# A change to a kernel

A Trainium2 kernel in raw Bass. Each change is traced through the code before it is run; then its result is given, and at the end why.

## The inputs

The reference program's inputs, by name, type and shape:

~~~text
r_dense_x: float32 [2048, 128]
ids: int32 [2048, 26]
tbl_0: float32 [12500, 128]
tbl_1: float32 [1250, 128]
tbl_2: float32 [12500, 128]
tbl_3: float32 [125000, 128]
tbl_4: float32 [12500, 128]
tbl_5: float32 [12500, 128]
tbl_6: float32 [1000, 128]
tbl_7: float32 [12500, 128]
tbl_8: float32 [1000, 128]
tbl_9: float32 [1250, 128]
tbl_10: float32 [12500, 128]
tbl_11: float32 [1000, 128]
tbl_12: float32 [1000, 128]
tbl_13: float32 [1000, 128]
tbl_14: float32 [1000, 128]
tbl_15: float32 [1250, 128]
tbl_16: float32 [1250, 128]
tbl_17: float32 [1250, 128]
tbl_18: float32 [1250, 128]
tbl_19: float32 [1250, 128]
tbl_20: float32 [1250, 128]
tbl_21: float32 [1000, 128]
tbl_22: float32 [1000, 128]
tbl_23: float32 [1250, 128]
tbl_24: float32 [1000, 128]
tbl_25: float32 [1000, 128]
W_top1: float32 [479, 512]
b_top1: float32 [512]
W_top2: float32 [512, 256]
b_top2: float32 [256]
W_top3: float32 [256, 1]
~~~

## The kernel

This version passes the check below.

~~~python
from contextlib import ExitStack
import numpy as np
import concourse.bass as bass
from concourse import mybir
from concourse.alu_op_type import AluOpType as ALU
ACT = mybir.ActivationFunctionType
F32 = mybir.dt.float32
F32R = mybir.dt.float32r
I32 = mybir.dt.int32
P = 128
B = 2048
D = 128
F = 26
TILES = B // P
CT = 2
CHUNKS = TILES // CT
CS = CT * P
Q = 32
QUADS = P // Q
ONE_HOT = [6, 8, 11, 12, 13, 14, 21, 22]
GATHERED = [f for f in range(F) if f not in ONE_HOT]
NO, NG = len(ONE_HOT), len(GATHERED)
ROWS = 1000
KT = 8
RP = ROWS // KT
DENSE = 26
ORDER = GATHERED + [DENSE] + ONE_HOT
NF = F + 1
NROW = NG + 1
GROUP = 4
GROUPS = [list(range(g, min(g + GROUP, NROW))) for g in range(0, NROW, GROUP)]
NGR = len(GROUPS)
GS = NF - 1
PK = (NF - 1) // 2
PAIRS = PK * NF
ZT = [(s, min(P, PAIRS - s)) for s in range(0, PAIRS, P)]
H1, H2 = 512, 256
T1, T2 = H1 // P, H2 // P
OH_RING = 16
UNITS = NO * KT
TR_USES = NO + CT * NGR
RAWS = 4
PARTS = 16
assert UNITS % OH_RING == 0 and PAIRS == NF * (NF - 1) // 2
def build(nc, t_, out):
    ctx = ExitStack()
    with ctx:
        def sb(name, shape, dt=F32):
            return ctx.enter_context(nc.sbuf_tensor(name, shape, dt))
        def pb(name, shape):
            return ctx.enter_context(nc.psum_tensor(name, shape, F32))
        def sem(name):
            return ctx.enter_context(nc.semaphore(name))
        gather_ids = [sb(f"gather_ids{t}", [P, F], I32) for t in range(CT)]
        rows = [sb(f"rows{t}", [P, NROW, D]) for t in range(CT)]
        xt = [sb(f"xt{t}", [P, P, NF]) for t in range(CT)]
        dense_t = [sb(f"dense_t{t}", [P, P]) for t in range(CT)]
        onehot_ids = sb("onehot_ids", [P, NO, CS], I32)
        ids_from = sb("ids_from", [P, NO, CS])
        onehot = sb("onehot", [P, OH_RING, CS], F32R)
        raw = [sb(f"raw{i}", [P, KT, D]) for i in range(RAWS)]
        table = sb("table", [P, NO, 2, KT, D], F32R)
        first_i = sb("first_i", [P, 1], I32)
        first = sb("first", [P, 1])
        ident = sb("ident", [P, P])
        lower = sb("lower", [P, PK, PK])
        zs = sb("zs", [P, GS, Q])
        packed = sb("packed", [P, PK, NF])
        zt = sb("zt", [P, len(ZT), P])
        h1 = sb("h1", [P, T1, P])
        h2 = sb("h2", [P, T2, P])
        w1 = sb("w1", [P, len(ZT) + 1, H1])
        w2 = sb("w2", [P, T1, H2])
        cols = sb("cols", [P, T1 + T2 + T2])
        y = sb("y", [P, TILES])
        ps_tr = [pb(f"ps_tr{i}", [P, 512]) for i in range(2)]
        ps_gram = [pb(f"ps_gram{t}", [P, Q, Q]) for t in range(CT)]
        ps_zt = pb("ps_zt", [P, 512])
        ps_mlp = pb("ps_mlp", [P, 512])
        ps_y = ps_zt[:, len(ZT) * P:len(ZT) * P + 1]
        s_gids = [sem(f"s_gids{t}") for t in range(CT)]
        s_oids = sem("s_oids")
        s_from = sem("s_from")
        s_dense = [sem(f"s_dense{t}") for t in range(CT)]
        s_rows = [[sem(f"s_rows{t}_{g}") for g in range(NGR)] for t in range(CT)]
        s_raw = [sem(f"s_raw{i}") for i in range(RAWS)]
        s_w = sem("s_w")
        s_cols = sem("s_cols")
        s_out = sem("s_out")
        s_ident = sem("s_ident")
        s_const = sem("s_const")
        s_first = sem("s_first")
        s_high = sem("s_high")
        s_low = sem("s_low")
        s_unit = sem("s_unit")
        s_unit_used = sem("s_unit_used")
        s_tr = sem("s_tr")
        s_evac = sem("s_evac")
        s_gram = sem("s_gram")
        s_zero = sem("s_zero")
        s_zs = sem("s_zs")
        s_pack1 = sem("s_pack1")
        s_packed = sem("s_packed")
        s_ztps = sem("s_ztps")
        s_zt = sem("s_zt")
        s_h1ps = sem("s_h1ps")
        s_h1 = sem("s_h1")
        s_h2ps = sem("s_h2ps")
        s_h2 = sem("s_h2")
        s_yps = sem("s_yps")
        s_y = sem("s_y")
        s_carrier = {e: sem(f"s_carrier_{e}") for e in ("dve", "pool", "sp")}
        dense_v = t_["r_dense_x"].rearrange("(p t) d -> p t d", t=TILES)
        ids_v = t_["ids"].rearrange("(p t) f -> p t f", t=TILES)
        def use_of_table(c, j):
            return j if isinstance(c, int) and c == 0 else (c * TR_USES) + (NGR + j)
        def use_of_group(c, t, g):
            return NO + g if t == 0 else (c * TR_USES) + (NO + t * NGR + g)
        def table_bank(c, j):
            return ps_tr[use_of_table(0 if isinstance(c, int) and c == 0 else 2, j) % 2]
        def group_bank(t, g):
            return ps_tr[use_of_group(0, t, g) % 2]
        groups = [f"T{g}" for g in range(NGR)]
        rest = " ".join(groups[4:])
        AFTER_LOOKUP = f"Z T0 3 L1 T1 4 T2 L2 2 T3 L3 3 {rest} 4".split()
        AFTER_GRAM = f"2 T0 2 T1 3 Z 1 T2 2 L1 T3 3 L2 {rest} 2 L3 1".split()
        LAST = f"T0 T1 Z T2 L1 T3 L2 L3 {rest}".split()
        def schedule(t, mlp, turn):
            order = AFTER_GRAM if t else AFTER_LOOKUP
            return [w for w in order if w.isdigit() or (turn if w[0] == "T" else mlp)]
        def tile_of(c, t, what):
            if what[0] == "T":
                return c, t + 1, int(what[1:])
            return (c, t - 1) if t > 0 else (c - 1, CT - 1)
        def row_copies(c, t, g):
            return ((c + t // CT) + 1) * (16 * len([r for r in GROUPS[g] if r < NG]))
        block = ctx.enter_context(nc.Block())
        @block.sync
        def _(sp):
            def load_gather_ids(c, t):
                sp.dma_start(gather_ids[t][:, :], ids_v[:, bass.ds(c * CT + t, 1), :].rearrange("p o f -> p (o f)")
                             ).then_inc(s_gids[t], 16)
            def load_dense(c, t):
                sp.dma_start(rows[t][:, NG, :], dense_v[:, bass.ds(c * CT + t, 1), :].rearrange("p o d -> p (o d)")
                             ).then_inc(s_dense[t], 16)
            def load_onehot_ids(c):
                sp.dma_start(onehot_ids[:, :, :].rearrange("p a s -> p (a s)"),
                             t_["ids_onehot"][bass.ds(c, 1), :].to_broadcast([P, NO * CS])).then_inc(s_oids, 16)
            def ahead(c):
                for t in range(CT):
                    for g in range(NGR):
                        n = len([r for r in GROUPS[g] if r < NG])
                        if n:
                            sp.wait_ge(s_rows[t][g], (c + 1) * (16 * n))
                            sp.sem_inc(s_carrier["sp"], 1)
                    load_gather_ids(c + 1, t)
                    if t == 0:
                        sp.wait_ge(s_from, c + 1)
                        sp.sem_inc(s_carrier["sp"], 1)
                        load_onehot_ids(c + 1)
                    sp.wait_ge(s_tr, (c * CT + (t + 1)) * NGR)
                    sp.sem_inc(s_carrier["sp"], 1)
                    load_dense(c + 1, t)
            for t in range(CT):
                load_gather_ids(0, t)
            for j, f in enumerate(ONE_HOT):
                if j >= RAWS:
                    sp.wait_ge(s_low, j - RAWS + 1)
                sp.dma_start(raw[j % RAWS][0:RP, :, :], t_[f"tbl_{f}"].rearrange("(p k) d -> p k d", k=KT)
                             ).then_inc(s_raw[j % RAWS], 16)
                if j == 0:
                    load_onehot_ids(0)
                    sp.dma_start(cols[:, :], t_["cols"]).then_inc(s_cols, 16)
            for t in range(CT):
                load_dense(0, t)
            full = sum(n == P for _, n in ZT)
            sp.dma_start(w1[:, 0:full, :], t_["w1"][0:full * P, :].rearrange("(k p) n -> p k n", p=P)).then_inc(s_w, 16)
            sp.dma_start(w1[0:ZT[-1][1], full, :], t_["w1"][full * P:PAIRS, :]).then_inc(s_w, 16)
            sp.dma_start(w1[:, len(ZT), :], t_["w1"][PAIRS:PAIRS + D, :]).then_inc(s_w, 16)
            sp.dma_start(w2[:, :, :], t_["W_top2"].rearrange("(k p) n -> p k n", p=P)).then_inc(s_w, 16)
            ahead(0)
            with sp.Fori(1, CHUNKS - 1) as c:
                ahead(c)
            sp.wait_ge(s_y, TILES)
            sp.dma_start(out.rearrange("(p t) o -> p (t o)", t=TILES), y[:, :]).then_inc(s_out, 16)
            sp.wait_ge(s_out, 16)
        @block.gpsimd
        def _(pool):
            def gather(c):
                for t in range(CT):
                    pool.wait_ge(s_gids[t], (c + 1) * 16)
                    if not isinstance(c, int) or c > 0:
                        pool.wait_ge(s_tr, ((c - 1) * CT + (t + 1)) * NGR)
                    pool.sem_inc(s_carrier["pool"], 1)
                    for r, f in enumerate(GATHERED):
                        pool.indirect_dma_start(
                            rows[t][:, r, :], None, t_[f"tbl_{f}"],
                            bass.IndirectOffsetOnAxis(ap=gather_ids[t][:, f:f + 1], axis=0)
                        ).then_inc(s_rows[t][r // GROUP], 16)
            pool.iota(first_i[:, :], pattern=[[0, 1]], base=0, channel_multiplier=-KT).then_inc(s_const, 1)
            pool.memset(ident[:, :], 0.0).then_inc(s_ident, 1)
            pool.memset(lower[:, :, :], 1.0).then_inc(s_const, 1)
            pool.wait_ge(s_ident, 1)
            pool.affine_select(out=ident[:, :], in_=ident[:, :], compare_op=ALU.not_equal, fill=1.0,
                               base=0, pattern=[[-1, P]], channel_multiplier=1).then_inc(s_ident, 1)
            pool.wait_ge(s_const, 2)
            pool.affine_select(out=lower[:, :, :], in_=lower[:, :, :], compare_op=ALU.is_gt, fill=0.0,
                               base=1, pattern=[[1, PK], [-1, PK]], channel_multiplier=0).then_inc(s_const, 1)
            gather(0)
            with pool.Fori(1, CHUNKS) as c:
                gather(c)
        @block.vector
        def _(dve):
            def make_units(c, lo, hi):
                for u in range(lo, hi):
                    j, k = divmod(u, KT)
                    if not isinstance(c, int) or c > 0:
                        dve.wait_ge(s_unit_used, (c - 1) * UNITS + (UNITS + u - OH_RING + 1))
                    elif u >= OH_RING:
                        dve.wait_ge(s_unit_used, u - OH_RING + 1)
                    nc.vector.tensor_scalar(onehot[0:RP, u % OH_RING, :], ids_from[0:RP, j, :],
                                            float(k), None, ALU.is_equal).then_inc(s_unit, 1)
            def units_start(c):
                dve.wait_ge(s_from, c + 1)
                make_units(c, 0, OH_RING)
            def pack(c, t):
                dve.wait_ge(s_gram, c * CT + (t + 1))
                nc.vector.transpose(zs[:, :, :], ps_gram[t][:, :, 0:GS].rearrange("p s g -> p g s")).then_inc(s_zs, 1)
                dve.wait_ge(s_zs, c * CT + (t + 1))
                if t > 0 or not isinstance(c, int) or c > 0:
                    dve.wait_ge(s_ztps, c * CT + t)
                nc.vector.tensor_copy(packed[:, :, :], zs[:, GS - 1:GS - 1 - PK:-1, NF - 1::-1][:, :, 0:NF]
                                      ).then_inc(s_pack1, 1)
                dve.wait_ge(s_pack1, c * CT + (t + 1))
                dve.sem_inc(s_carrier["dve"], 1)
                nc.vector.copy_predicated(packed[:, :, 0:PK], lower[:, :, :].bitcast(I32), zs[:, 0:PK, 0:PK]
                                          ).then_inc(s_packed, 1)
            for t in range(CT):
                nc.vector.memset(ps_gram[t][:, :, :], 0.0).then_inc(s_zero, 1)
            dve.wait_ge(s_const, 1)
            nc.vector.tensor_copy(first[:, :], first_i[:, :]).then_inc(s_first, 1)
            for j in range(NO):
                dve.wait_ge(s_high, j + 1)
                nc.vector.tensor_tensor(table[0:RP, j, 1, :, :], raw[j % RAWS][0:RP, :, :],
                                        table[0:RP, j, 0, :, :].bitcast(F32), ALU.subtract).then_inc(s_low, 1)
                if j == 0:
                    dve.wait_ge(s_from, 1)
                make_units(0, j * KT, (j + 1) * KT)
            dve.wait_ge(s_const, 3)
            pack(0, 0)
            units_start(1)
            def chunk(c):
                pack(c - 1, CT - 1)
                make_units(c, OH_RING, UNITS)
                for t in range(CT - 1):
                    pack(c, t)
            with dve.Fori(1, CHUNKS - 1) as c:
                chunk(c)
                units_start(c + 1)
            chunk(CHUNKS - 1)
            pack(CHUNKS - 1, CT - 1)
        @block.scalar
        def _(act):
            def evac_table(c, j):
                act.wait_ge(s_unit_used, c * UNITS + (j + 1) * KT)
                if j == 0 and (not isinstance(c, int) or c > 0):
                    act.wait_ge(s_gram, c * CT)
                for t in range(CT):
                    i = nc.scalar.copy(xt[t][:, :, NROW + j], table_bank(c, j)[:, t * P:(t + 1) * P])
                i.then_inc(s_evac, 1)
            def evac_tables(c):
                for j in range(NO):
                    evac_table(c, j)
            def shift_ids(c):
                act.wait_ge(s_oids, (c + 1) * 16)
                if not isinstance(c, int) or c > 0:
                    act.wait_ge(s_unit, c * UNITS)
                nc.scalar.activation(ids_from[0:RP, :, :], onehot_ids[0:RP, :, :], ACT.Identity,
                                     bias=first[0:RP, :]).then_inc(s_from, 1)
            def evac_group(c, t, g):
                act.wait_ge(s_tr, (c * CT + t) * NGR + (g + 1))
                if g == 0 and (t >= CT or not isinstance(c, int) or c > 0):
                    act.wait_ge(s_gram, c * CT + (t - CT + 1))
                n, a = len(GROUPS[g]), GROUPS[g][0]
                bank, x = group_bank(t, g), xt[t % CT]
                if NG in GROUPS[g]:
                    k = GROUPS[g].index(NG)
                    nc.scalar.copy(dense_t[t % CT][:, :], bank[:, k * P:(k + 1) * P])
                nc.scalar.copy(x[:, :, a:a + n].rearrange("p s f -> p f s"),
                               bank[:, 0:n * P].rearrange("p (f s) -> p f s", f=n)).then_inc(s_evac, 1)
            def evac_zt(c, t):
                act.wait_ge(s_ztps, c * CT + (t + 1))
                full = sum(n == P for _, n in ZT)
                nc.scalar.copy(zt[:, 0:full, :].rearrange("p k s -> p (k s)"), ps_zt[:, 0:full * P])
                nc.scalar.copy(zt[0:ZT[-1][1], full, :], ps_zt[0:ZT[-1][1], full * P:(full + 1) * P]).then_inc(s_zt, 1)
            def relu1(c, t):
                act.wait_ge(s_h1ps, c * CT + (t + 1))
                for j in range(T1):
                    i = nc.scalar.activation(h1[:, j, :], ps_mlp[:, j * P:(j + 1) * P], ACT.Relu,
                                             bias=cols[:, j:j + 1])
                i.then_inc(s_h1, 1)
            def relu2(c, t):
                act.wait_ge(s_h2ps, c * CT + (t + 1))
                for j in range(T2):
                    i = nc.scalar.activation(h2[:, j, :], ps_mlp[:, j * P:(j + 1) * P], ACT.Relu,
                                             bias=cols[:, T1 + j:T1 + j + 1])
                i.then_inc(s_h2, 1)
            def keep_y(c, t):
                act.wait_ge(s_yps, c * CT + (t + 1))
                nc.scalar.copy(y[:, bass.ds(c * CT + t, 1)], ps_y).then_inc(s_y, 1)
            work = {"Z": evac_zt, "L1": relu1, "L2": relu2, "L3": keep_y, "T": evac_group}
            def do(c, t, what):
                work[what.rstrip("01234") if what[0] == "T" else what](*tile_of(c, t, what))
            def step(c, t, mlp=True, turn=True):
                for what in schedule(t, mlp, turn):
                    if not what.isdigit():
                        do(c, t, what)
            def high(j):
                act.wait_ge(s_raw[j % RAWS], 16 * (j // RAWS + 1))
                nc.scalar.copy(table[0:RP, j, 0, :, :], raw[j % RAWS][0:RP, :, :]).then_inc(s_high, 1)
            high(0)
            act.wait_ge(s_first, 1)
            shift_ids(0)
            for j in range(1, min(RAWS, NO)):
                high(j)
            act.wait_ge(s_cols, 16)
            for j in range(NO):
                evac_table(0, j)
                if j + RAWS < NO:
                    high(j + RAWS)
            for g in range(NGR):
                evac_group(0, 0, g)
            step(0, 0, mlp=False)
            shift_ids(1)
            step(0, 1)
            with act.Fori(1, CHUNKS - 1) as c:
                evac_tables(c)
                step(c, 0)
                shift_ids(c + 1)
                step(c, 1)
            evac_tables(CHUNKS - 1)
            step(CHUNKS - 1, 0, turn=False)
            for what in LAST:
                do(CHUNKS - 1, 0 if what[0] == "T" else 1, what)
            for what in ("Z", "L1", "L2", "L3"):
                work[what](CHUNKS - 1, CT - 1)
        @block.tensor
        def _(pe):
            def bank_free(use):
                if not isinstance(use, int) or use >= 2:
                    pe.wait_ge(s_evac, use - 1)
            def lookup(c):
                for j in range(NO):
                    bank_free(use_of_table(c, j))
                    for k in range(KT):
                        pe.wait_ge(s_unit, c * UNITS + (j * KT + k + 1))
                        if isinstance(c, int) and c == 0 and k == 0:
                            pe.wait_ge(s_low, j + 1)
                        for part in range(2):
                            i = nc.tensor.matmul(table_bank(c, j)[:, 0:CS], table[0:RP, j, part, k, :],
                                                 onehot[0:RP, (j * KT + k) % OH_RING, :],
                                                 start=(k == 0 and part == 0), stop=(k == KT - 1 and part == 1))
                        i.then_inc(s_unit_used, 1)
            def turn(c, t, g):
                bank_free(use_of_group(c, t, g))
                if any(r < NG for r in GROUPS[g]):
                    pe.wait_ge(s_rows[t % CT][g], row_copies(c, t, g))
                if NG in GROUPS[g]:
                    pe.wait_ge(s_dense[t % CT], ((c + t // CT) + 1) * 16)
                for k, r in enumerate(GROUPS[g]):
                    i = nc.tensor.transpose(group_bank(t, g)[:, k * P:(k + 1) * P], rows[t % CT][:, r, :], ident[:, :])
                i.then_inc(s_tr, 1)
            def gram(c, t, lo, hi):
                if lo == 0:
                    pe.wait_ge(s_evac, use_of_group(c, t + 1, 0))
                    if not isinstance(c, int) or c > 0:
                        pe.wait_ge(s_zs, (c - 1) * CT + (t + 1))
                    else:
                        pe.wait_ge(s_zero, CT)
                for s in range(lo, hi):
                    for q in range(QUADS):
                        i = nc.tensor.matmul(ps_gram[t][q * Q:q * Q + GS, s, 0:GS], xt[t][:, q * Q + s, 0:GS],
                                             xt[t][:, q * Q + s, 1:NF], start=True, stop=True)
                if hi == Q:
                    i.then_inc(s_gram, 1)
            def turn_pairs(c, t):
                pe.wait_ge(s_packed, c * CT + (t + 1))
                if t > 0 or not isinstance(c, int) or c > 0:
                    pe.wait_ge(s_y, c * CT + t)
                flat = packed[:, :, :].rearrange("p k i -> p (k i)")
                for k, (a, n) in enumerate(ZT):
                    i = nc.tensor.transpose(ps_zt[0:n, k * P:(k + 1) * P], flat[:, a:a + n], ident[:, :])
                i.then_inc(s_ztps, 1)
            def layer1(c, t):
                pe.wait_ge(s_zt, c * CT + (t + 1))
                if t > 0 or not isinstance(c, int) or c > 0:
                    pe.wait_ge(s_h2, c * CT + t)
                else:
                    pe.wait_ge(s_w, 16 * 4)
                for j in range(T1):
                    for k in range(len(ZT) + 1):
                        n = ZT[k][1] if k < len(ZT) else D
                        x = zt[0:n, k, :] if k < len(ZT) else dense_t[t][:, :]
                        i = nc.tensor.matmul(ps_mlp[:, j * P:(j + 1) * P], w1[0:n, k, j * P:(j + 1) * P], x,
                                             start=(k == 0), stop=(k == len(ZT)))
                i.then_inc(s_h1ps, 1)
            def layer2(c, t):
                pe.wait_ge(s_h1, c * CT + (t + 1))
                for j in range(T2):
                    for k in range(T1):
                        i = nc.tensor.matmul(ps_mlp[:, j * P:(j + 1) * P], w2[:, k, j * P:(j + 1) * P], h1[:, k, :],
                                             start=(k == 0), stop=(k == T1 - 1))
                i.then_inc(s_h2ps, 1)
            def layer3(c, t):
                pe.wait_ge(s_h2, c * CT + (t + 1))
                for k in range(T2):
                    i = nc.tensor.matmul(ps_y, h2[:, k, :], cols[:, T1 + T2 + k:T1 + T2 + k + 1],
                                         start=(k == 0), stop=(k == T2 - 1))
                i.then_inc(s_yps, 1)
            work = {"Z": turn_pairs, "L1": layer1, "L2": layer2, "L3": layer3, "T": turn}
            def do(c, t, what):
                work[what.rstrip("01234") if what[0] == "T" else what](*tile_of(c, t, what))
            def step(c, t, mlp=True, turn=True):
                done = 0
                for what in schedule(t, mlp, turn):
                    if what.isdigit():
                        gram(c, t, done, done + int(what) * (Q // PARTS))
                        done += int(what) * (Q // PARTS)
                    else:
                        do(c, t, what)
                assert done == Q
            pe.wait_ge(s_ident, 2)
            pe.wait_ge(s_cols, 16)
            lookup(0)
            for g in range(NGR):
                turn(0, 0, g)
            step(0, 0, mlp=False)
            step(0, 1)
            with pe.Fori(1, CHUNKS - 1) as c:
                lookup(c)
                step(c, 0)
                step(c, 1)
            lookup(CHUNKS - 1)
            step(CHUNKS - 1, 0, turn=False)
            for what in LAST:
                do(CHUNKS - 1, 0 if what[0] == "T" else 1, what)
            gram(CHUNKS - 1, 1, 0, Q)
            for what in ("Z", "L1", "L2", "L3"):
                work[what](CHUNKS - 1, CT - 1)
def pair_row(a, b):
    f, g = min(a, b), max(a, b)
    return f * NF - f * (f + 1) // 2 + (g - f - 1)
def kernel(**inputs):
    import concourse.bacc as bacc
    from concourse.bass_utils import run_bass_kernel_spmd
    nc = bacc.Bacc("TRN2", target_bir_lowering=False, num_devices=1)
    x = {name: np.ascontiguousarray(a) for name, a in inputs.items()}
    slots = [(i, k) if i < k else (NF - 1 - i, NF - k) for k in range(1, PK + 1) for i in range(NF)]
    perm = [pair_row(ORDER[f], ORDER[g]) for f, g in slots] + list(range(PAIRS, PAIRS + D))
    arrays = {name: x[name] for name in ["r_dense_x", "ids", "W_top2"] + [f"tbl_{f}" for f in range(F)]}
    arrays["w1"] = x["W_top1"][perm]
    arrays["cols"] = np.ascontiguousarray(np.concatenate(
        [x["b_top1"].reshape(T1, P), x["b_top2"].reshape(T2, P), x["W_top3"].reshape(T2, P)]).T)
    ids = x["ids"].reshape(P, CHUNKS, CT, F)[:, :, :, ONE_HOT]
    arrays["ids_onehot"] = np.ascontiguousarray(ids.transpose(1, 3, 2, 0)).reshape(CHUNKS, NO * CS)
    t_ = {n: nc.dram_tensor(f"in_{n}", a.shape, mybir.dt.from_np(a.dtype), kind="ExternalInput").ap()
          for n, a in arrays.items()}
    out = nc.dram_tensor("out_y", (B, 1), F32, kind="ExternalOutput").ap()
    build(nc, t_, out)
    r = run_bass_kernel_spmd(nc, [{f"in_{n}": a for n, a in arrays.items()}], core_ids=[0])
    return r.results[0]["out_y"]
~~~

## The check

Each version is built for the chip and then run in the instruction-level simulator with its race detector on. The run must end, and the outputs must be finite and agree with the reference within bounds. A version can fail by a data race, a semaphore race, a deadlock, NaN or inf, wrong values, a read of memory that it has not written, or a refusal by the build. The simulator fills memory that was never written with NaN and refuses most reads of bytes that still belong to an earlier tile.

## Change 1, to the kernel above

~~~diff
--- before.py
+++ after.py
@@ -39,8 +39,10 @@
 OH_RING = 16
 UNITS = NO * KT
 TR_USES = NO + CT * NGR
-RAWS = 4
-PARTS = 16
+RAWS = 2
+SETS = 2
+SS = P // SETS
+BLOCK = 64
 assert UNITS % OH_RING == 0 and PAIRS == NF * (NF - 1) // 2
 def build(nc, t_, out):
     ctx = ExitStack()
@@ -53,9 +55,8 @@
             return ctx.enter_context(nc.semaphore(name))
         gather_ids = [sb(f"gather_ids{t}", [P, F], I32) for t in range(CT)]
         rows = [sb(f"rows{t}", [P, NROW, D]) for t in range(CT)]
-        xt = [sb(f"xt{t}", [P, P, NF]) for t in range(CT)]
+        xt = [sb(f"xt{t}", [P, P, 2, Q], F32R) for t in range(CT)]
         dense_t = [sb(f"dense_t{t}", [P, P]) for t in range(CT)]
-        onehot_ids = sb("onehot_ids", [P, NO, CS], I32)
         ids_from = sb("ids_from", [P, NO, CS])
         onehot = sb("onehot", [P, OH_RING, CS], F32R)
         raw = [sb(f"raw{i}", [P, KT, D]) for i in range(RAWS)]
@@ -65,7 +66,8 @@
         ident = sb("ident", [P, P])
         lower = sb("lower", [P, PK, PK])
         zs = sb("zs", [P, GS, Q])
-        packed = sb("packed", [P, PK, NF])
+        packed = [sb(f"packed{u}", [P, PK, NF]) for u in range(SETS)]
+        join = sb("join", [P, SS])
         zt = sb("zt", [P, len(ZT), P])
         h1 = sb("h1", [P, T1, P])
         h2 = sb("h2", [P, T2, P])
@@ -74,7 +76,7 @@
         cols = sb("cols", [P, T1 + T2 + T2])
         y = sb("y", [P, TILES])
         ps_tr = [pb(f"ps_tr{i}", [P, 512]) for i in range(2)]
-        ps_gram = [pb(f"ps_gram{t}", [P, Q, Q]) for t in range(CT)]
+        ps_gram = pb("ps_gram", [P, Q, BLOCK])
         ps_zt = pb("ps_zt", [P, 512])
         ps_mlp = pb("ps_mlp", [P, 512])
         ps_y = ps_zt[:, len(ZT) * P:len(ZT) * P + 1]
@@ -96,8 +98,10 @@
         s_unit_used = sem("s_unit_used")
         s_tr = sem("s_tr")
         s_evac = sem("s_evac")
+        s_xlow = sem("s_xlow")
+        s_join = sem("s_join")
+        s_pad = sem("s_pad")
         s_gram = sem("s_gram")
-        s_zero = sem("s_zero")
         s_zs = sem("s_zs")
         s_pack1 = sem("s_pack1")
         s_packed = sem("s_packed")
@@ -110,6 +114,9 @@
         s_yps = sem("s_yps")
         s_y = sem("s_y")
         s_carrier = {e: sem(f"s_carrier_{e}") for e in ("dve", "pool", "sp")}
+        def xt_group(t, g, part):
+            a, n = GROUPS[g][0], len(GROUPS[g])
+            return xt[t][:, :, part, a:a + n].rearrange("p s f -> p f s")
         dense_v = t_["r_dense_x"].rearrange("(p t) d -> p t d", t=TILES)
         ids_v = t_["ids"].rearrange("(p t) f -> p t f", t=TILES)
         def use_of_table(c, j):
@@ -122,15 +129,18 @@
             return ps_tr[use_of_group(0, t, g) % 2]
         groups = [f"T{g}" for g in range(NGR)]
         rest = " ".join(groups[4:])
-        AFTER_LOOKUP = f"Z T0 3 L1 T1 4 T2 L2 2 T3 L3 3 {rest} 4".split()
-        AFTER_GRAM = f"2 T0 2 T1 3 Z 1 T2 2 L1 T3 3 L2 {rest} 2 L3 1".split()
+        AFTER_LOOKUP = f"Z T0 G0 L1 T1 G1 T2 L2 T3 {rest} L3".split()
+        AFTER_GRAM = f"G0 T0 Z T1 L1 T2 U G1 T3 L2 {rest} L3".split()
         LAST = f"T0 T1 Z T2 L1 T3 L2 L3 {rest}".split()
         def schedule(t, mlp, turn):
             order = AFTER_GRAM if t else AFTER_LOOKUP
-            return [w for w in order if w.isdigit() or (turn if w[0] == "T" else mlp)]
+            asked = {"T": turn, "U": turn, "G": True}
+            return [w for w in order if asked.get(w[0], mlp)]
         def tile_of(c, t, what):
-            if what[0] == "T":
-                return c, t + 1, int(what[1:])
+            if what[0] in "TG":
+                return c, t + (what[0] == "T"), int(what[1:])
+            if what == "U":
+                return c + 1,
             return (c, t - 1) if t > 0 else (c - 1, CT - 1)
         def row_copies(c, t, g):
             return ((c + t // CT) + 1) * (16 * len([r for r in GROUPS[g] if r < NG]))
@@ -144,7 +154,7 @@
                 sp.dma_start(rows[t][:, NG, :], dense_v[:, bass.ds(c * CT + t, 1), :].rearrange("p o d -> p (o d)")
                              ).then_inc(s_dense[t], 16)
             def load_onehot_ids(c):
-                sp.dma_start(onehot_ids[:, :, :].rearrange("p a s -> p (a s)"),
+                sp.dma_start(ids_from[:, :, :].bitcast(I32).rearrange("p a s -> p (a s)"),
                              t_["ids_onehot"][bass.ds(c, 1), :].to_broadcast([P, NO * CS])).then_inc(s_oids, 16)
             def ahead(c):
                 for t in range(CT):
@@ -155,7 +165,7 @@
                             sp.sem_inc(s_carrier["sp"], 1)
                     load_gather_ids(c + 1, t)
                     if t == 0:
-                        sp.wait_ge(s_from, c + 1)
+                        sp.wait_ge(s_unit, (c + 1) * UNITS)
                         sp.sem_inc(s_carrier["sp"], 1)
                         load_onehot_ids(c + 1)
                     sp.wait_ge(s_tr, (c * CT + (t + 1)) * NGR)
@@ -223,22 +233,44 @@
             def units_start(c):
                 dve.wait_ge(s_from, c + 1)
                 make_units(c, 0, OH_RING)
-            def pack(c, t):
-                dve.wait_ge(s_gram, c * CT + (t + 1))
-                nc.vector.transpose(zs[:, :, :], ps_gram[t][:, :, 0:GS].rearrange("p s g -> p g s")).then_inc(s_zs, 1)
-                dve.wait_ge(s_zs, c * CT + (t + 1))
+            def pack(c, t, u):
+                n = (c * CT + t) * SETS
+                if u > 0 or t > 0 or not isinstance(c, int) or c > 0:
+                    dve.wait_ge(s_packed, n + u)
+                dve.wait_ge(s_gram, n + (u + 1))
+                for h in range(2):
+                    half = slice(h * BLOCK, (h + 1) * BLOCK)
+                    nc.vector.transpose(zs[half, :, :], ps_gram[half, :, h * GS:(h + 1) * GS].rearrange("p s g -> p g s")
+                                        ).then_inc(s_zs, 1)
+                dve.wait_ge(s_zs, (n + (u + 1)) * 2)
                 if t > 0 or not isinstance(c, int) or c > 0:
                     dve.wait_ge(s_ztps, c * CT + t)
-                nc.vector.tensor_copy(packed[:, :, :], zs[:, GS - 1:GS - 1 - PK:-1, NF - 1::-1][:, :, 0:NF]
+                nc.vector.tensor_copy(packed[u][:, :, :], zs[:, GS - 1:GS - 1 - PK:-1, NF - 1::-1][:, :, 0:NF]
                                       ).then_inc(s_pack1, 1)
-                dve.wait_ge(s_pack1, c * CT + (t + 1))
+                dve.wait_ge(s_pack1, n + (u + 1))
                 dve.sem_inc(s_carrier["dve"], 1)
-                nc.vector.copy_predicated(packed[:, :, 0:PK], lower[:, :, :].bitcast(I32), zs[:, 0:PK, 0:PK]
+                nc.vector.copy_predicated(packed[u][:, :, 0:PK], lower[:, :, :].bitcast(I32), zs[:, 0:PK, 0:PK]
                                           ).then_inc(s_packed, 1)
+            def low_group(c, t, g):
+                dve.wait_ge(s_evac, use_of_group(c, t, g) + 1)
+                n = len(GROUPS[g])
+                nc.vector.tensor_tensor(xt_group(t % CT, g, 1),
+                                        group_bank(t, g)[:, 0:n * P].rearrange("p (f s) -> p f s", f=n),
+                                        xt_group(t % CT, g, 0).bitcast(F32), ALU.subtract).then_inc(s_xlow, 1)
+            work = {"G": pack, "T": low_group, "U": units_start}
+            def step(c, t, turn=True):
+                for what in schedule(t, False, turn):
+                    work[what[0]](*tile_of(c, t, what))
             for t in range(CT):
-                nc.vector.memset(ps_gram[t][:, :, :], 0.0).then_inc(s_zero, 1)
+                nc.vector.memset(xt[t][:, :, :, NF:Q].bitcast(F32), 0.0).then_inc(s_pad, 1)
             dve.wait_ge(s_const, 1)
             nc.vector.tensor_copy(first[:, :], first_i[:, :]).then_inc(s_first, 1)
+            nc.vector.memset(join[:, :], 0.0).then_inc(s_join, 1)
+            dve.wait_ge(s_join, 1)
+            dve.wait_ge(s_ident, 2)
+            for q in range(QUADS):
+                lanes = slice(q * Q, (q + 1) * Q)
+                nc.vector.tensor_copy(join[lanes, q // 2:SS:2], ident[lanes, lanes]).then_inc(s_join, 1)
             for j in range(NO):
                 dve.wait_ge(s_high, j + 1)
                 nc.vector.tensor_tensor(table[0:RP, j, 1, :, :], raw[j % RAWS][0:RP, :, :],
@@ -246,47 +278,49 @@
                 if j == 0:
                     dve.wait_ge(s_from, 1)
                 make_units(0, j * KT, (j + 1) * KT)
+            for g in range(NGR):
+                low_group(0, 0, g)
             dve.wait_ge(s_const, 3)
-            pack(0, 0)
-            units_start(1)
-            def chunk(c):
-                pack(c - 1, CT - 1)
+            step(0, 0)
+            step(0, 1)
+            with dve.Fori(1, CHUNKS - 1) as c:
                 make_units(c, OH_RING, UNITS)
-                for t in range(CT - 1):
-                    pack(c, t)
-            with dve.Fori(1, CHUNKS - 1) as c:
-                chunk(c)
-                units_start(c + 1)
-            chunk(CHUNKS - 1)
-            pack(CHUNKS - 1, CT - 1)
+                step(c, 0)
+                step(c, 1)
+            make_units(CHUNKS - 1, OH_RING, UNITS)
+            step(CHUNKS - 1, 0, turn=False)
+            for what in LAST:
+                if what[0] == "T":
+                    low_group(*tile_of(CHUNKS - 1, 0, what))
+            for u in range(SETS):
+                pack(CHUNKS - 1, CT - 1, u)
         @block.scalar
         def _(act):
             def evac_table(c, j):
                 act.wait_ge(s_unit_used, c * UNITS + (j + 1) * KT)
                 if j == 0 and (not isinstance(c, int) or c > 0):
-                    act.wait_ge(s_gram, c * CT)
+                    act.wait_ge(s_gram, c * CT * SETS)
                 for t in range(CT):
-                    i = nc.scalar.copy(xt[t][:, :, NROW + j], table_bank(c, j)[:, t * P:(t + 1) * P])
+                    for part in range(2):
+                        i = nc.scalar.copy(xt[t][:, :, part, NROW + j],
+                                           table_bank(c, j)[:, part * CS + t * P:part * CS + (t + 1) * P])
                 i.then_inc(s_evac, 1)
             def evac_tables(c):
                 for j in range(NO):
                     evac_table(c, j)
             def shift_ids(c):
                 act.wait_ge(s_oids, (c + 1) * 16)
-                if not isinstance(c, int) or c > 0:
-                    act.wait_ge(s_unit, c * UNITS)
-                nc.scalar.activation(ids_from[0:RP, :, :], onehot_ids[0:RP, :, :], ACT.Identity,
+                nc.scalar.activation(ids_from[0:RP, :, :], ids_from[0:RP, :, :].bitcast(I32), ACT.Identity,
                                      bias=first[0:RP, :]).then_inc(s_from, 1)
             def evac_group(c, t, g):
                 act.wait_ge(s_tr, (c * CT + t) * NGR + (g + 1))
                 if g == 0 and (t >= CT or not isinstance(c, int) or c > 0):
-                    act.wait_ge(s_gram, c * CT + (t - CT + 1))
-                n, a = len(GROUPS[g]), GROUPS[g][0]
-                bank, x = group_bank(t, g), xt[t % CT]
+                    act.wait_ge(s_gram, (c * CT + (t - CT + 1)) * SETS)
+                n, bank = len(GROUPS[g]), group_bank(t, g)
                 if NG in GROUPS[g]:
                     k = GROUPS[g].index(NG)
                     nc.scalar.copy(dense_t[t % CT][:, :], bank[:, k * P:(k + 1) * P])
-                nc.scalar.copy(x[:, :, a:a + n].rearrange("p s f -> p f s"),
+                nc.scalar.copy(xt_group(t % CT, g, 0),
                                bank[:, 0:n * P].rearrange("p (f s) -> p f s", f=n)).then_inc(s_evac, 1)
             def evac_zt(c, t):
                 act.wait_ge(s_ztps, c * CT + (t + 1))
@@ -310,10 +344,10 @@
                 nc.scalar.copy(y[:, bass.ds(c * CT + t, 1)], ps_y).then_inc(s_y, 1)
             work = {"Z": evac_zt, "L1": relu1, "L2": relu2, "L3": keep_y, "T": evac_group}
             def do(c, t, what):
-                work[what.rstrip("01234") if what[0] == "T" else what](*tile_of(c, t, what))
+                work[what[0] if what[0] in "TG" else what](*tile_of(c, t, what))
             def step(c, t, mlp=True, turn=True):
                 for what in schedule(t, mlp, turn):
-                    if not what.isdigit():
+                    if what[0] not in "GU":
                         do(c, t, what)
             def high(j):
                 act.wait_ge(s_raw[j % RAWS], 16 * (j // RAWS + 1))
@@ -352,17 +386,22 @@
             def lookup(c):
                 for j in range(NO):
                     bank_free(use_of_table(c, j))
+                    if j < 2 and (not isinstance(c, int) or c > 0):
+                        pe.wait_ge(s_xlow, c * CT * NGR + (NGR - 1 + j))
                     for k in range(KT):
                         pe.wait_ge(s_unit, c * UNITS + (j * KT + k + 1))
                         if isinstance(c, int) and c == 0 and k == 0:
                             pe.wait_ge(s_low, j + 1)
                         for part in range(2):
-                            i = nc.tensor.matmul(table_bank(c, j)[:, 0:CS], table[0:RP, j, part, k, :],
-                                                 onehot[0:RP, (j * KT + k) % OH_RING, :],
-                                                 start=(k == 0 and part == 0), stop=(k == KT - 1 and part == 1))
+                            i = nc.tensor.matmul(table_bank(c, j)[:, part * CS:(part + 1) * CS],
+                                                 table[0:RP, j, part, k, :], onehot[0:RP, (j * KT + k) % OH_RING, :],
+                                                 start=(k == 0 and part == 0), stop=(k == KT - 1),
+                                                 skip_group_check=True)
                         i.then_inc(s_unit_used, 1)
             def turn(c, t, g):
                 bank_free(use_of_group(c, t, g))
+                if t > 0 or g >= 2:
+                    pe.wait_ge(s_xlow, (c * CT + t) * NGR + (g - 1))
                 if any(r < NG for r in GROUPS[g]):
                     pe.wait_ge(s_rows[t % CT][g], row_copies(c, t, g))
                 if NG in GROUPS[g]:
@@ -370,26 +409,34 @@
                 for k, r in enumerate(GROUPS[g]):
                     i = nc.tensor.transpose(group_bank(t, g)[:, k * P:(k + 1) * P], rows[t % CT][:, r, :], ident[:, :])
                 i.then_inc(s_tr, 1)
-            def gram(c, t, lo, hi):
-                if lo == 0:
-                    pe.wait_ge(s_evac, use_of_group(c, t + 1, 0))
-                    if not isinstance(c, int) or c > 0:
-                        pe.wait_ge(s_zs, (c - 1) * CT + (t + 1))
-                    else:
-                        pe.wait_ge(s_zero, CT)
-                for s in range(lo, hi):
-                    for q in range(QUADS):
-                        i = nc.tensor.matmul(ps_gram[t][q * Q:q * Q + GS, s, 0:GS], xt[t][:, q * Q + s, 0:GS],
-                                             xt[t][:, q * Q + s, 1:NF], start=True, stop=True)
-                if hi == Q:
-                    i.then_inc(s_gram, 1)
+            def gram(c, t, u):
+                n = (c * CT + t) * SETS
+                if u == 0:
+                    pe.wait_ge(s_xlow, (c * CT + (t + 1)) * NGR)
+                    if t == 0:
+                        pe.wait_ge(s_evac, use_of_group(c, 1, 0))
+                    if isinstance(c, int) and c == 0 and t == 0:
+                        pe.wait_ge(s_pad, CT)
+                if u > 0 or t > 0 or not isinstance(c, int) or c > 0:
+                    pe.wait_ge(s_zs, (n + u) * 2)
+                for k in range(SS // 2):
+                    s0 = u * SS + 2 * k
+                    both = xt[t][:, s0:s0 + 2, :, :].rearrange("p s h f -> p (s h f)")
+                    for part in range(2):
+                        i = nc.tensor.matmul(ps_gram[:, k, 0:2 * GS], both, xt[t][:, s0:s0 + 2, part, 1:NF],
+                                             start=(part == 0), stop=(part == 1))
+                i.then_inc(s_gram, 1)
             def turn_pairs(c, t):
-                pe.wait_ge(s_packed, c * CT + (t + 1))
+                pe.wait_ge(s_packed, (c * CT + (t + 1)) * SETS)
                 if t > 0 or not isinstance(c, int) or c > 0:
                     pe.wait_ge(s_y, c * CT + t)
-                flat = packed[:, :, :].rearrange("p k i -> p (k i)")
-                for k, (a, n) in enumerate(ZT):
-                    i = nc.tensor.transpose(ps_zt[0:n, k * P:(k + 1) * P], flat[:, a:a + n], ident[:, :])
+                else:
+                    pe.wait_ge(s_join, 1 + QUADS)
+                for u in range(SETS):
+                    flat = packed[u][:, :, :].rearrange("p k i -> p (k i)")
+                    for k, (a, n) in enumerate(ZT):
+                        i = nc.tensor.matmul(ps_zt[0:n, k * P + u * SS:k * P + (u + 1) * SS], flat[:, a:a + n],
+                                             join[:, :], start=True, stop=True)
                 i.then_inc(s_ztps, 1)
             def layer1(c, t):
                 pe.wait_ge(s_zt, c * CT + (t + 1))
@@ -417,18 +464,13 @@
                     i = nc.tensor.matmul(ps_y, h2[:, k, :], cols[:, T1 + T2 + k:T1 + T2 + k + 1],
                                          start=(k == 0), stop=(k == T2 - 1))
                 i.then_inc(s_yps, 1)
-            work = {"Z": turn_pairs, "L1": layer1, "L2": layer2, "L3": layer3, "T": turn}
+            work = {"Z": turn_pairs, "L1": layer1, "L2": layer2, "L3": layer3, "T": turn, "G": gram}
             def do(c, t, what):
-                work[what.rstrip("01234") if what[0] == "T" else what](*tile_of(c, t, what))
+                work[what[0] if what[0] in "TG" else what](*tile_of(c, t, what))
             def step(c, t, mlp=True, turn=True):
-                done = 0
                 for what in schedule(t, mlp, turn):
-                    if what.isdigit():
-                        gram(c, t, done, done + int(what) * (Q // PARTS))
-                        done += int(what) * (Q // PARTS)
-                    else:
+                    if what != "U":
                         do(c, t, what)
-                assert done == Q
             pe.wait_ge(s_ident, 2)
             pe.wait_ge(s_cols, 16)
             lookup(0)
@@ -444,7 +486,8 @@
             step(CHUNKS - 1, 0, turn=False)
             for what in LAST:
                 do(CHUNKS - 1, 0 if what[0] == "T" else 1, what)
-            gram(CHUNKS - 1, 1, 0, Q)
+            for u in range(SETS):
+                gram(CHUNKS - 1, CT - 1, u)
             for what in ("Z", "L1", "L2", "L3"):
                 work[what](CHUNKS - 1, CT - 1)
 def pair_row(a, b):
~~~

### Trace

Step 1. Inventory, in diff order.
- Constants: `RAWS = 2`, `SETS = 2`, `SS = 64`, `BLOCK = 64`; `PARTS` goes.
- SBUF: `xt` becomes `[P, P, 2, Q]` F32R; `onehot_ids` goes; `packed` is doubled; `join` `[P, 64]` is new.
- PSUM: one `ps_gram` `[P, 32, 64]`.
- Semaphores: `s_xlow`, `s_join`, `s_pad` added, `s_zero` removed; helper `xt_group`.
- Schedules carry `G`, `T`, `U`; `tile_of` is adapted.
- SP: ids land in `ids_from`, gated by `s_unit`.
- DVE: `pack` per set, `low_group`, pad memsets, `join`, new order.
- ACT: four copies per table, in-place `shift_ids`, `s_gram` scaled by `SETS`.
- PE: lookup parts in separate columns, `s_xlow` waits, paired gram, join matmuls.

Step 2. Space. PSUM: `ps_tr` takes 2 banks, `ps_gram` 32·64·4 = 8 KiB = 4, `ps_zt` and `ps_mlp` one each: 8 exactly. SBUF bytes per partition: gather_ids 208, rows 19456, xt 65536, dense_t 1024, ids_from 8192, onehot 16384, raw 8192, table 65536, first pair 8, ident 512, lower 676, zs 3328, packed 2808, join 256, zt 1536, h1 2048, h2 1024, w1 8192, w2 4096, cols 32, y 64. The sum is 209108, and 32-byte rounding adds about 140. The Trainium skill's SBUF page gives about 208 KiB usable, 212992. Roughly 3.7 KB remain.

Step 3. Does the lookup lose one part through the start flag? For k=0, part 0 writes columns 0..255 with start and part 1 writes 256..511 without it. The PSUM page says a start clears the bits of the whole 2 KiB bank over the written quadrants. M is 128, so all four are cleared and part 1 overwrites. Later k values add. `part * CS + t * P` reads high at 0/128 and low at 256/384, into `xt[..., part, NROW + j]`. Both parts are stored.

Step 4. Gram geometry. `both` has 2·2·32 = 128 columns: quadrants 0..3 are first sample high, first low, second high, second low. The moving operand has 52 columns, 26 per sample. Over both parts, the two matmuls accumulate into `ps_gram[:, k, 0:52]`; each k takes 256 bytes, so eight fit a bank and none straddles. Each start precedes its own part 1 directly, and cleared bits of older k regions do no harm. Are features 27..31 unwritten? `memset(xt[t][:, :, :, NF:Q]...)` fills both parts, and `pe.wait_ge(s_pad, CT)` stands before the first gram. Columns 0..18 come from `evac_group` and `low_group`, 19..26 from the tables.

Step 5. Pack and join. Half 0 reads rows 0..63 at columns 0..25, half 1 rows 64..127 at 26..51, hence matching samples only. Each 32×32 block transpose puts k on the partition, so `zs[q*32+k, g, f]` belongs to sample `u*64 + 2k + q//2`. `join[lanes, q // 2:SS:2]` has 32 columns and puts its one at column 2k + q//2. The matmul therefore adds the high and low rows into `zt` column u·64+2k+q//2. All four part products are included. For k=2, n is 95, within the bank. `s_join` reaches 1+4 before the first `Z`, which is (0,0), the `else` branch. The DVE waits for `s_ident` 2 and the zero memset first.

Step 6. Does PE overwrite a transpose bank before DVE has subtracted from it? TR_USES is 18. `low_group` of (c,t,g) raises `s_xlow` to (2c+t)·5+g+1. Turn (c,t,g) reuses the bank of use−2. For g=2 the wait is base+1, group 0 done. For g=0, t=1 in chunk 0, use 13 follows use 11, group 3, whose count is 4; the wait is 5−1 = 4. Lookup c=1, j=0 is use 23, after use 21, group (0,2,3), count 14; the wait is 10+4. For j=1 it is 15. Later tables reuse table banks, covered by `bank_free`. ACT and DVE in the same bank are ordered by `s_evac >= use + 1`, and the next ACT access follows a PE write that waited for `s_xlow`. The bank-collision warning is met.

Step 7. `ps_gram` reuse: gram n+u waits `s_zs` for 2(n+u); each pack adds two. Gram (0,0,1) waits 2, (3,1,0) has n=14 and waits 28, (7,1,1) waits 62. The DVE reads only after `s_gram` n+u+1. `zs` is rewritten after `s_packed` n+u, so the predicated copy has finished reading. `packed[u]` waits `s_ztps` 2c+t, the previous tile's join matmuls, while `turn_pairs` waits for both sets. These same-engine chains carry semaphores throughout.

Step 8. `xt` overwrite. Evac of (c,2,0) waits `s_gram` (2c+1)·2, both sets of (c,0). Evac of (c,1,0), c>0, waits 4c, both sets of (c−1,1). Tables wait 4c too. `low_group` follows the evacuation. For the reading side, gram t=0 waits `s_xlow` (2c+1)·5 and `s_evac` 18c+13, every table; at t=1 tables are already covered.

Step 9. Is there a cycle? Steady step (c,0), PE: Z T0 G0 L1 T1 G1 T2 L2 T3 T4 L3; DVE: T0 G0 T1 G1 T2 T3 T4. DVE G0 needs `s_ztps` 2c, given by Z. PE G1 needs G0 packed. PE T2, T3 and T4 need DVE T0, T1 and T2, each reachable. Step (c,1), PE: G0 T0 Z T1 L1 T2 G1 T3 L2 T4 L3; DVE: G0 T0 T1 T2 U G1 T3 T4. DVE G0 needs Z of (c,0), whose packs ended in the previous step; PE T2 needs DVE T0, which follows. U needs `s_from` c+2, from `shift_ids(c + 1)` before ACT's second step; that needs SP's load, gated by `s_unit` (c+1)·64, finished before DVE's step (c,0). Last chunk: DVE does G0 G1, then T0..T4, then two packs; PE does both grams, LAST, then both grams. Pack (7,1,0) needs `s_ztps` 15, met in LAST. The trips agree.

Step 10. In-place ids: the DMA writes after all 64 comparisons of the preceding chunk; ACT waits for the full 16 per load, and DVE waits `s_from` before comparing. Element sizes match, and each element is read before it is written. Is removing ACT's `s_unit` wait unsafe? SP's `sp.wait_ge(s_unit, (c + 1) * UNITS)` supplies the order through the DMA.

Step 11. `RAWS = 2`: load j waits `s_low` j−1, so raw j−2 is consumed. ACT does high(0), high(1), then evac j and high(j+2); DVE j=2 waits for high(2), which needs unit_used 8, available from ring slots 0..15. No circularity. `dense_t[0]` is rewritten at T4 of step (c,1), after PE passed L1 of (c,0).

Step 12. Operand rules: `low_group` has one PSUM and one SBUF input, so the single-PSUM-input limit holds. PSUM writes come from PE only, fp32. Halves start at partitions 0 and 64. The pad memset writes through an F32 view for an F32R read; the Trainium skill does not say whether a builder check objects, though zero is exact in any rounding. High plus low retains precision.

Step 13. Weighing. No fault was met. The riskiest new access is DVE's subtraction from the shared `ps_tr` banks, closed by `pe.wait_ge(s_xlow, (c * CT + t) * NGR + (g - 1))` and its lookup twin. Residual risks are the narrow SBUF margin and the builder's view of fp32r operands. The forecast is a pass.

Verdict before the run: it passes the check (chance of passing: 80 in 100).

### Result

The version passed the check.

## Why change 1 passed

A near version failed with a data race:

~~~text
RaceCondition: Single-core race (core 0)
READ(lower) without proper synchronization with prior op WRITE(lower) which is Pool instruction #10, but this READ is only synchronized with Pool instructions through #9.
Prior Instruction I-198 :  PL TensorScalarAffineSelect wait:S[s_const]>=2 out=[dt.float32@lower_set:[[169, 128], [1, 169]]] in=[R[Pool_zero], dt.float32@lower_set:[[169, 128], [1, 169]]] base=1 pattern=[[1, 13], [-1, 13]] channel_multiplier=0 compare_op=AluOpType.is_gt fill_value=nan  update:S[s_const]++1
[cut]
~~~

From that version to this one:

~~~diff
--- before.py
+++ after.py
@@ -103,5 +103,4 @@
         s_pad = sem("s_pad")
         s_gram = sem("s_gram")
-        s_zero = sem("s_zero")
         s_zs = sem("s_zs")
         s_pack1 = sem("s_pack1")
@@ -237,4 +236,6 @@
             def pack(c, t, u):
                 n = (c * CT + t) * SETS
+                if u > 0 or t > 0 or not isinstance(c, int) or c > 0:
+                    dve.wait_ge(s_packed, n + u)
                 dve.wait_ge(s_gram, n + (u + 1))
                 for h in range(2):
@@ -280,4 +281,5 @@
             for g in range(NGR):
                 low_group(0, 0, g)
+            dve.wait_ge(s_const, 3)
             step(0, 0)
             step(0, 1)
~~~

The deciding place is the mask `lower`, which Pool builds and DVE reads in `copy_predicated(packed[u][:, :, 0:PK], lower[:, :, :].bitcast(I32), ...)`. Pool's final `affine_select` on it raises `s_const` to 3, and `dve.wait_ge(s_const, 3)` stands just before `step(0, 0)`, so every pack follows the finished mask.

The near version lacks that wait. Its earlier DVE wait is only `s_const` 1, and `s_ident` 2 covers `ident`. The message names READ(lower) against the Pool `TensorScalarAffineSelect` that waits `S[s_const]>=2` and updates `s_const`; this is exactly the missing edge. The rule comes from the message and the code: a cross-engine read needs a wait that covers the last write, and long intervening work is no wait.

The near version also lacks `dve.wait_ge(s_packed, n + u)`, which orders the rewrite of `zs` after the preceding predicated copy has read it. The message does not mention `zs`, so that line's separate effect is not run. The `s_zero` line is an unused declaration. Among the other new hand-overs, the `ps_tr` banks are closed by `s_xlow`, `ps_gram` by `s_zs`, and the reloading of `ids_from` by the `s_unit` gate. The simulator pass settles nothing about the chip.

The trace in hindsight. The outcome was right, and steps 6 to 8 carry most of it: their `s_xlow`, `s_zs` and `s_gram` counts recount correctly, and step 7 names the `s_packed` wait for `zs`. No step checks `lower` or `s_const` 3, the edge that the near version broke, so the closing was incomplete. Step 9 is false in "PE G1 needs G0 packed": that gram waits `s_zs` at 2(n + 1), which counts G0's two transposes, not its packing. The conclusion of no cycle stands. Step 2's sum of 209108 bytes and 140 of rounding recount. The pass settles step 12's open doubt about the builder and the F32 pad view, and step 13's doubt about the SBUF margin.

To carry over. When a change reorders an engine's stream and rewrites a consumer, list every operand it reads, one-time constants from another engine included, and find the wait that covers each operand's last write.
